# A change to a kernel

A Trainium2 kernel in raw Bass. Each change is traced through the code before it is run; then its result is given, and at the end why.

## The inputs

From the reference program:

~~~python
kernel_name = 'mk_vit_tower_d1_tok_img4096_r4_6351e1'
~~~

The reference program's inputs, by name, type and shape:

~~~text
x: float32 [32, 128, 64, 2]
L0_tok_log_dt: float32 [128]
L0_tok_B: float32 [128, 64, 2]
L0_tok_inv_A_real: float32 [128, 64]
L0_tok_A_imag: float32 [128, 64]
L0_attn_weight: float32 [1024, 1024]
L0_attn_bias: float32 [1024]
L0_ffn_W: float32 [1024, 1024]
L0_ffn_b: float32 [1024]
L0_ffn_A: float32 [4, 8, 1024]
L0_ffn_Bm: float32 [4, 1024, 8]
L0_ffn_Wr: float32 [4, 1024]
~~~

## The kernel

This version passes the check below. Parts that the changes do not touch are left out, as marked.

~~~python
from contextlib import ExitStack
from math import factorial, log, pi
import concourse.bass as bass
from concourse import mybir
F32 = mybir.dt.float32
F32R = mybir.dt.float32r
F16 = mybir.dt.float16
BF16 = mybir.dt.bfloat16
U32 = mybir.dt.uint32
ALU = mybir.AluOpType
ACT = mybir.ActivationFunctionType
AX = mybir.AxisListType
P = 128
C, H, N = 32, 128, 64
L = 1024
E, R = 4, 8
ER = E * R
G = ER + E
KB = L // P
HT = 8
TT = HT * C
TILES = H // HT
SUB = TT // P
HS = P // C
KL = 3 * ER + 2
HALF = L // 2
XSCALE = 256.0
WSCALE = 2.0 ** 14
LORA_SCALE = 2.0
EPS = 1e-5
MAGIC = 1.5 * 2.0 ** 23
TWO_PI_HI = 6.28125
TWO_PI_LO = 2 * pi - TWO_PI_HI
TURN_HI = 0.15915493667125702
TURN_LO = 1 / (2 * pi) - TURN_HI
LN2 = log(2)
LN2_HI = 0.693359375
LN2_LO = LN2 - LN2_HI
EXPS = 14
NOT_SIGN = 0x7FFFFFFF
EXPONENT = 0x7F800000
ROOT = 2.0 ** 64
SPLITS = (0, 1, 2, 3, 4, 5, 8, 6, 9, 7, 10, 11, 12, 13, 14, 15)
BELOW_PI = 3.1415925
BELOW_TWO_PI = 6.283185
NA = KB + 2
PRE = EXPS + 40
def at_least(engine, semaphore, value):
    if isinstance(value, int) and value <= 0:
        return
    engine.wait_ge(semaphore, value)
def program(nc, x, log_dt, B, inv_A_real, A_imag, attn_w, attn_b, ffn_w, ffn_b, lora_a, lora_b,
            gate_w, out):
    with ExitStack() as ctx:
        def sb(name, shape, dt=F32):
            return ctx.enter_context(nc.sbuf_tensor(name, shape, dt))
        def sem(name):
            return ctx.enter_context(nc.semaphore(name))
# ... lines 59 to 96 left out
        result = sb("result", [P, SUB, L])
        junk = sb("junk", [P, L], BF16)
        stat_1 = sb("stat_1", [P, 8])
        stat_2 = sb("stat_2", [P, 8])
# ... lines 101 to 112 left out
        def by_token(buffer, part):
            return buffer.bitcast(F16).rearrange("p (s l) -> p s l", s=2)[:, part, :]
        def x1_part(part, first=False):
            return (x2[:, 1, :] if first else x1[:, :]).bitcast(F16).rearrange("p (s k t) -> p s k t", s=2, k=KB)[:, part, :, :]
        def x2_part(i, part):
            return x2[:, i, :].bitcast(F16).rearrange("p (s k t) -> p s k t", s=2, k=KB)[:, part, :, :]
        ps_g1 = ctx.enter_context(nc.psum_tensor("ps_g1", [P, 2, HALF], F32))
        ps_g2 = ctx.enter_context(nc.psum_tensor("ps_g2", [P, 2, HALF], F32))
        ps_a = ctx.enter_context(nc.psum_tensor("ps_a", [P, 2, HALF], F32))
        ps_x = ctx.enter_context(nc.psum_tensor("ps_x", [P, HALF], F32))
        ps_p = ctx.enter_context(nc.psum_tensor("ps_p", [P, HALF], F32))
        def whole(ps):
            return ps[:, :, :].rearrange("p a b -> p (a b)")
        s_const = sem("constants_ready")
        s_small = sem("small_inputs_loaded")
# ... lines 128 to 135 left out
        s_wload = [sem(f"weight_block_loaded_{n}") for n in range(2 * KB)]
        s_wg = sem("lora_a_loaded")
        s_wgn = sem("lora_a_loaded_for_norm")
        s_norm = sem("weight_squares_summed")
        s_rows = sem("weight_row_squares_summed")
        s_diag = sem("weight_norms_read")
        s_top = sem("weight_top_over_blocks")
        s_wall = sem("weight_top_over_partitions")
        s_wt = sem("attn_weight_block_transposed")
        s_wf, s_wf_0 = sem("ffn_weight_transposed"), sem("first_ffn_rows_transposed")
        s_power = sem("weight_power_done")
        s_whi = sem("weight_hi_done")
        s_wlo = sem("weight_lo_done")
        s_wg_t = sem("lora_a_transposed")
        s_wg_hi = sem("lora_a_hi_done")
        s_wg_lo = sem("lora_a_lo_done")
        s_lb = sem("lora_b_loaded")
        s_lbn = sem("lora_b_split")
        s_lbt = sem("lora_b_transposed")
# ... lines 155 to 170 left out
        s_ssq1, s_ssq2 = sem("square_sum1_ready"), sem("square_sum2_ready")
        s_log1, s_log2 = sem("log_var1_ready"), sem("log_var2_ready")
        s_y1, s_y2 = sem("rstd_guess1_ready"), sem("rstd_guess2_ready")
# ... lines 174 to 197 left out
        def raw_block(n):
            return attn_slots[n] if n < KB else stage[:, n - KB, :]
        def attn_columns(n, part, ks):
            return (wa_hi, wa_lo)[part][:, ks, n * P:(n + 1) * P]
        def attn_pieces(n):
            ps = (ps_g1, ps_g2, ps_g1, ps_g2, ps_g2, None, ps_g2, None)[n]
            if ps is None:
                return [(ps_x[:, :], slice(0, 4)), (ps_p[:, :], slice(4, KB))]
            return [(whole(ps), slice(0, KB))]
        def ffn_split(n, part):
            if n < KB + 3:
                return by_token((h2_tok[:, 1, :], result[:, 0, :], result[:, 1, :])[n - KB], part)
            return by_token(stage[:, n - KB - 2, :], part)
        def ffn_columns(n, part):
            return (wf_hi, wf_lo)[part][:, :, (n - KB) * P:(n - KB + 1) * P]
        def split_done(n):
            return SPLITS.index(n) + 1
        area = {"y": y[:, :], "x1_tok": x1_tok[:, :], "params": params[:, :], "x1": x1[:, :],
                "m": m[:, :, :, :].rearrange("p a b c -> p (a b c)"),
                "h_tok": h_tok[:, :, :].rearrange("p a b -> p (a b)"),
                "m_im": m_im[:, :, :].rearrange("p a b -> p (a b)")}
        used = dict.fromkeys(area, 0)
        def scratch(where, *shape):
            n = 1
            for k in shape:
                n *= k
            a = area[where][:, used[where]:used[where] + n]
            used[where] += n
            assert used[where] <= area[where].shape[1], where
            if len(shape) == 3:
                return a.rearrange("p (a b c) -> p a b c", b=shape[1], c=shape[2])
            return a if len(shape) == 1 else a.rearrange("p (a b) -> p a b", b=shape[-1])
        exps = scratch("params", 2 + 5 * N)
        ldt, ia = exps[:, 0:1], exps[:, 1:1 + N]
# ... lines 232 to 253 left out
        def after(t, i):
            return (t, 1) if i == 0 else (t + 1, 0)
        def before(t, i):
            return (t - 1, 1) if i == 0 else (t, 0)
        def columns(T, i):
            return bass.ds(T * HT + HS * i, HS)
        block = ctx.enter_context(nc.Block())
        @block.sync
        def _(sp):
            for dst, src in ((ldt, log_dt.rearrange("(h a) -> h a", a=1)), (ia, inv_A_real), (ai, A_imag),
                             (bb, B)):
                sp.dma_start(dst, src).then_inc(s_small, 16)
            def load_x(T):
                at_least(sp, s_xt, T)
                for i in range(SUB):
                    for twice in range(2):
                        sp.dma_start(x_raw[:, i, twice, :], x_rows[columns(T, i), :, :]).then_inc(s_x, 16)
            def turn_weights(first, end):
                for n in range(first, end):
                    for part, ready in enumerate((s_whi, s_wlo)):
                        sp.wait_ge(ready, split_done(n))
                        sp.dma_start_transpose(ffn_columns(n, part), ffn_split(n, part))\
                            .then_inc(s_wf_0 if n == KB else s_wf, 16)
            def turn_x1(t, i):
                first = (t, i) == (0, 1)
                if first:
                    sp.wait_ge(s_wt, 5)
                else:
                    at_least(sp, s_g1, 2 * t + i)
                sp.wait_ge(s_hi1, 2 * t + i + 1)
                sp.dma_start_transpose(x1_part(0, first), by_token(x1_tok[:, :], 0)).then_inc(s_x1, 16)
                sp.wait_ge(s_lo1, 2 * t + i + 1)
                sp.dma_start_transpose(x1_part(1, first), by_token(x1_tok[:, :], 1)).then_inc(s_x1, 16)
            def turn_x2(t, i):
                if (t, i) == (0, 1):
                    sp.wait_ge(s_g1, 2)
                at_least(sp, s_g2, 2 * t + i - 1)
                sp.wait_ge(s_hi2, 2 * t + i + 1)
                sp.dma_start_transpose(x2_part(i, 0), by_token(x2_tok, 0)).then_inc(s_x2, 16)
                sp.wait_ge(s_lo2, 2 * t + i + 1)
                sp.dma_start_transpose(x2_part(i, 1), by_token(x2_tok, 1)).then_inc(s_x2, 16)
            def store(t, i):
                sp.wait_ge(s_result, 2 * t + i + 1)
                for q in range(HS):
                    sp.dma_start(out_rows[HT * t + HS * i + q, :, :], result[q * C:(q + 1) * C, i, :])\
                        .then_inc(s_out[i], 16)
            def load_lora_a(rows, landed):
                sp.dma_start(rows[0:ER, :], lora_a.rearrange("e r i -> (e r) i")).then_inc(landed, 16)
                sp.dma_start(rows[ER:G, :], gate_w).then_inc(landed, 16)
# ... lines 303 to 340 left out
            for o in range(2):
                sp.wait_ge(s_result_last, o + 1)
                for q in range(HS if o == 0 else 2):
                    sp.dma_start(out_rows[HT * t + HS + q, :, o * HALF:(o + 1) * HALF],
                                 result[q * C:(q + 1) * C, 1, o * HALF:(o + 1) * HALF]).then_inc(s_out[1], 16)
            sp.wait_ge(s_out[0], 64 * TILES)
            sp.wait_ge(s_out[1], 64 * (TILES - 1) + 128)
        @block.tensor
        def _(pe):
            def turn_x(T):
                pe.wait_ge(s_x, 64 * T + 64)
                at_least(pe, s_xt_sb, T)
                for part in range(2):
                    for i in range(SUB):
                        rows = x_raw[:, i, :, :].rearrange("p d (n r) -> p r (d n)", r=2)[:, part, :]
                        mm = pe.transpose(ps_x[:, part * TT + i * P:part * TT + (i + 1) * P], rows,
                                          ident[:, :])
                mm.then_inc(s_xt, 1)
            def s4(T, i):
                if isinstance(T, int) and (T, i) == (0, 0):
                    pe.wait_ge(s_u_0, 1)
                else:
                    pe.wait_ge(s_u, T + 1)
                pe.wait_ge(s_m, 2 * T + i + 1)
                at_least(pe, s_xn1, 2 * T + i)
                for a in range(KB):
                    for q in range(HS):
                        mm = pe.matmul(ps_a[q * C:(q + 1) * C, a // 4, (a % 4) * P:(a % 4 + 1) * P],
                                       m[:, i, q, a * C:(a + 1) * C], u[:, HS * i + q, :], start=True, stop=True)
                mm.then_inc(s_s4, 1)
            def attn_part(t, i, ks, halves=(0, 1), ps=ps_g1):
                for k in ks:
                    for part, ws in ((0, wa_hi), (0, wa_lo), (1, wa_hi)):
                        for o in halves:
                            mm = pe.matmul(ps[:, o, :], x1_part(part, ps is ps_g2)[:, k, :], ws[:, k, o * HALF:(o + 1) * HALF],
                                           start=k == 0 and part == 0 and ws is wa_hi,
                                           stop=k == KB - 1 and part == 1)
                return mm
            def attn(t, i):
                pe.wait_ge(s_x1, 32 * (2 * t + i + 1))
                at_least(pe, s_h2, 2 * t + i)
                attn_part(t, i, range(KB)).then_inc(s_g1, 1)
            def add_squares(rows, ps_low, ps_high, first, last):
                for k in range(KB):
                    part = rows[:, k * P:(k + 1) * P]
                    mm = pe.matmul((ps_low, ps_high)[k // 4][:, k % 4 * P:(k % 4 + 1) * P], part, part,
                                   start=first and k % 4 == 0, stop=last and k % 4 == 3)
                return mm
            def square_attn(first, end):
                for n in range(first, end):
                    pe.wait_ge(s_wload[n], 16)
                    mm = add_squares(raw_block(n), ps_g2[:, 0, :], ps_g2[:, 1, :], n == 0, n == KB - 1)
                if end == KB:
                    mm.then_inc(s_norm, 1)
            def square_ffn(first, end):
                for n in range(first, end):
                    pe.wait_ge(s_wload[n], 16)
                    add_squares(raw_block(n), ps_x, ps_p, n == KB, False)
            def square_lora_a():
                pe.wait_ge(s_wgn, 32)
                add_squares(wg_norm_rows, ps_x, ps_p, False, True).then_inc(s_norm, 1)
            def turn_weight(n):
                for ps, ks in attn_pieces(n):
                    for k in range(ks.start, ks.stop):
                        mm = pe.transpose(ps[:, (k - ks.start) * P:(k - ks.start + 1) * P],
                                          raw_block(n)[:, k * P:(k + 1) * P], ident[:, :])
                mm.then_inc(s_wt, 1)
            def project(t, i):
                pe.wait_ge(s_x2, 32 * (2 * t + i + 1))
                at_least(pe, s_lora_sb, 2 * t + i)
                x2_hi, x2_lo = x2_part(i, 0), x2_part(i, 1)
                for k in range(KB):
                    pe.matmul(ps_p[:, 0:2 * G], x2_hi[:, k, :], wg[:, k, :, :].rearrange("p a b -> p (a b)"),
                              start=k == 0, stop=False)
                    mm = pe.matmul(ps_p[:, 0:G], x2_lo[:, k, :], wg_hi[:, k, :], start=False, stop=k == KB - 1)
                mm.then_inc(s_proj, 1)
            def ffn_part(t, i, ks):
                if 0 in ks:
                    at_least(pe, s_result, 2 * t + i)
                x2_hi, x2_lo = x2_part(i, 0), x2_part(i, 1)
                for k in ks:
                    for xs, ws in ((x2_hi, wf_hi), (x2_hi, wf_lo), (x2_lo, wf_hi)):
                        for o in range(2):
                            pe.matmul(ps_g2[:, o, :], xs[:, k, :], ws[:, k, o * HALF:(o + 1) * HALF],
                                      start=k == 0 and xs is x2_hi and ws is wf_hi, stop=False)
            def turn_lora(t, i):
                pe.wait_ge(s_soft, 6 * (2 * t + i) + 6)
                pe.transpose(ps_p[0:KL, P:2 * P], lora_split[:, :].bitcast(F32), ident[:, :])\
                    .then_inc(s_lora_t, 1)
            def ffn_end(t, i):
                pe.wait_ge(s_lora_sb, 2 * t + i + 1)
                for o in range(2):
                    mm = pe.matmul(ps_g2[:, o, :], lora_t[:, :], lb[:, o * HALF:(o + 1) * HALF],
                                   start=False, stop=True)
                mm.then_inc(s_g2, 1)
            def turn_lora_a():
                pe.wait_ge(s_wg, 32)
                for k in range(KB):
                    mm = pe.transpose(ps_p[:, k * G:(k + 1) * G], wg_rows[:, k * P:(k + 1) * P], ident[0:G, 0:G])
                mm.then_inc(s_wg_t, 1)
            def turn_lora_b():
                pe.wait_ge(s_lbn, 3)
                pe.wait_ge(s_h2, 1)
                for o in range(2):
                    for j in range(4):
                        mm = pe.transpose(ps_g1[0:KL, o, j * P:(j + 1) * P], lbn[:, 4 * o + j, :].bitcast(F32),
                                          ident[:, :])
                    mm.then_inc(s_lbt, 1)
# ... lines 449 to 454 left out
            square_attn(2, KB)
            turn_x(0)
            pe.wait_ge(s_pre_act, 6)
            for first, dst, ready in ((0, ps_g1, PRE - 1), (N, ps_a, PRE)):
                pe.wait_ge(s_pre_dve, ready)
                for a in range(KB):
                    mm = pe.transpose(dst[:, a // 4, (a % 4) * P:(a % 4 + 1) * P], qn[:, a, first:first + 2 * N],
# ... lines 462 to 465 left out
            pe.wait_ge(s_xt_sb, 1)
            pe.wait_ge(s_pre_act, 3)
            square_ffn(KB, KB + 2)
            pe.wait_ge(s_diag, 1)
            turn_weight(1)
            pe.wait_ge(s_q, 2)
            s4(0, 0)
            square_ffn(KB + 2, KB + 4)
            square_lora_a()
            pe.wait_ge(s_wlo, split_done(0))
            turn_weight(2)
            pe.wait_ge(s_wlo, split_done(1))
            turn_weight(3)
            pe.wait_ge(s_wlo, split_done(3))
            turn_weight(4)
            pe.wait_ge(s_diag, 2)
            turn_weight(5)
            pe.wait_ge(s_wlo, split_done(4))
            turn_weight(6)
            pe.wait_ge(s_x1, 32)
            attn_part(0, 0, range(0, 4), (0,))
            s4(0, 1)
            pe.wait_ge(s_wlo, split_done(5))
            turn_weight(7)
            attn_part(0, 0, range(4, KB), (0,))
            pe.wait_ge(s_wlo, split_done(7))
            attn_part(0, 0, range(KB), (1,)).then_inc(s_g1, 1)
            turn_x(1)
            turn_lora_a()
            pe.wait_ge(s_x1, 64)
            attn_part(0, 1, range(KB), ps=ps_g2).then_inc(s_g1, 1)
            turn_lora_b()
            pe.wait_ge(s_wg_hi, 1)
            pe.wait_ge(s_wg_lo, 1)
            project(0, 0)
            pe.wait_ge(s_lb_sb, 2)
            pe.wait_ge(s_wf_0, 32)
            pe.wait_ge(s_wf, 32 * (KB - 1))
            pe.wait_ge(s_h2, 2)
            def ffn(t, i):
                ffn_part(t, i, range(0, 6))
                turn_lora(t, i)
                ffn_part(t, i, range(6, KB))
                ffn_end(t, i)
            def step(t, i):
                b = before(t, i)
                s4(*after(t, i))
                attn(t, i)
                project(*b)
                ffn(*b)
            ffn(0, 0)
            s4(1, 0)
            project(0, 1)
            ffn(0, 1)
            turn_x(2)
            s4(1, 1)
            attn(1, 0)
            step(1, 1)
            with pe.Fori(2, TILES - 1) as t:
                turn_x(t + 1)
                step(t, 0)
                step(t, 1)
            t = TILES - 1
            step(t, 0)
            attn(t, 1)
            project(t, 0)
            ffn_part(t, 0, range(0, 6))
            turn_lora(t, 0)
            ffn_part(t, 0, range(6, KB))
            ffn_end(t, 0)
            project(t, 1)
            pe.wait_ge(s_h2, 2 * TILES)
            for o in range(2):
                cols = slice(o * HALF, (o + 1) * HALF)
                for k in range(KB):
                    if (o, k) == (0, 6):
                        turn_lora(t, 1)
                    for part, ws in ((0, wf_hi), (0, wf_lo), (1, wf_hi)):
                        pe.matmul(ps_g1[:, o, :], x2_part(1, part)[:, k, :], ws[:, k, cols],
                                  start=k == 0 and part == 0 and ws is wf_hi, stop=False)
                pe.wait_ge(s_lora_sb, 2 * TILES)
                pe.matmul(ps_g1[:, o, :], lora_t[:, :], lb[:, cols], start=False, stop=True).then_inc(s_g2_last, 1)
        @block.scalar
        def _(act):
            def copy_x(T):
                act.wait_ge(s_xt, T + 1)
                at_least(act, s_terms, 4 * T)
                act.activation(x_t[:, :, :].rearrange("p a b -> p (a b)"), ps_x[:, :], ACT.Copy)\
                    .then_inc(s_xt_sb, 1)
            def phases(T):
                at_least(act, s_frac, T)
                for k in range(HT):
                    a = act.activation(phase[:, k, :], steps_b[:, :], ACT.Identity,
                                       scale=z_turn[:, bass.ds(T * HT + k, 1)], bias=quarter[:, :])
                a.then_inc(s_quarter, 1)
            def first_decays(half):
                for k in range(HS * half, HS * half + HS):
                    a = act.activation(decay[:, k, :], steps_b[:, :], ACT.Exp, scale=z_re[:, k:k + 1])
                a.then_inc((s_decay_0, s_decay)[half], 1)
            def decays(T):
                act.wait_ge(s_u, T)
                for k in range(HT):
                    a = act.activation(decay[:, k, :], steps_b[:, :], ACT.Exp,
                                       scale=z_re[:, bass.ds(T * HT + k, 1)])
                a.then_inc(s_decay, 1)
            def sines(T):
                act.wait_ge(s_frac, T + 1)
                act.activation(turn[:, :, :], turn[:, :, :], ACT.Sin, scale=-BELOW_TWO_PI).then_inc(s_sin, 1)
                act.preload_act_table_set("natural_log_exp_and_others")
            def square_1(T, i):
                act.wait_ge(s_nm1, 2 * T + i + 1)
                act.activation(junk[:, :], whole(ps_a), ACT.Square, bias=stat_1[:, 1:2],
                               accum_out=stat_1[:, 2:3]).then_inc(s_ssq1, 1)
            def square_2(t, i):
                act.wait_ge(s_nm2, 2 * t + i + 1)
                act.activation(junk[:, :], h2_tok[:, i, :], ACT.Square, bias=stat_2[:, 1:2],
                               accum_out=stat_2[:, 2:3]).then_inc(s_ssq2, 1)
            def rstd_guess(T, i, stat, ready, log, done):
                act.wait_ge(ready, 2 * T + i + 1)
                act.activation(stat[:, 3:4], stat[:, 2:3], ACT.Ln, bias=eps[:, :], scale=1 / L).then_inc(log, 1)
                act.wait_ge(log, 2 * T + i + 1)
                act.activation(stat[:, 4:5], stat[:, 3:4], ACT.Exp, scale=-0.5).then_inc(done, 1)
            def high_1(T, i):
                act.wait_ge(s_xn1, 2 * T + i + 1)
                at_least(act, s_x1, 32 * (2 * T + i))
                act.activation(by_token(x1_tok[:, :], 0), y[:, :], ACT.Copy).then_inc(s_hi1, 1)
            def high_2(t, i):
                act.wait_ge(s_xn2, 2 * t + i + 1)
                at_least(act, s_x2, 32 * (2 * t + i))
                act.activation(by_token(x2_tok, 0), xn[:, :], ACT.Copy).then_inc(s_hi2, 1)
            def gate_exp(t, i):
                act.wait_ge(s_soft, 6 * (2 * t + i) + 2)
                act.activation(gates[:, :], proj[:, ER:G], ACT.Exp, scale=unscale[:, 1:2], bias=stat_g[:, 1:2],
                               accum_out=stat_g[:, 2:3]).then_inc(s_gexp, 1)
            def square_rows(*blocks):
                for n in blocks:
                    act.wait_ge(s_wload[n], 16)
                    at_least(act, s_rows, n - KB - KB // 2)
                    act.activation(junk[:, :], raw_block(n), ACT.Square,
                                   accum_out=norms[:, n - KB:n - KB + 1]).then_inc(s_rows, 1)
            def attn_hi(*blocks):
                for n in blocks:
                    act.wait_ge(s_power, 5)
                    act.wait_ge(s_wt, n + 1)
                    for ps, ks in attn_pieces(n):
                        a = act.activation(attn_columns(n, 0, ks), ps.rearrange("p (k o) -> p k o", o=P), ACT.Copy,
                                           scale=scale[:, 0:1])
                    a.then_inc(s_whi, 1)
            def ffn_hi(*blocks):
                for n in blocks:
                    act.wait_ge(s_power, 10)
                    if n < KB + 3:
                        act.wait_ge(s_wt, (2, 6, 7)[n - KB])
                    else:
                        act.wait_ge(s_wlo, split_done(n - 2))
                    act.activation(ffn_split(n, 0), raw_block(n), ACT.Copy, scale=scale[:, 1:2]).then_inc(s_whi, 1)
            act.preload_act_table_set("exp_and_others")
            act.wait_ge(s_fill, 1)
            act.wait_ge(s_small, 64)
            act.wait_ge(s_pre_dve, EXPS + 1)
            act.activation(th, zr[:, 0, :], ACT.Tanh, scale=0.5).then_inc(s_pre_act, 1)
            act.activation(ex, zr[:, 0, :], ACT.Exp).then_inc(s_pre_act, 1)
            act.wait_ge(s_pre_pe, 1)
            act.activation(z_re[:, :], ps_p[:, 0:P], ACT.Copy).then_inc(s_pre_act, 1)
# ... lines 630 to 656 left out
            attn_hi(0, 1)
            square_1(0, 0)
            rstd_guess(0, 0, stat_1, s_ssq1, s_log1, s_y1)
            square_rows(12, 13)
            high_1(0, 0)
            attn_hi(2, 3)
            square_rows(14, 15)
            attn_hi(4, 5)
            ffn_hi(8)
            attn_hi(6)
            ffn_hi(9)
            attn_hi(7)
            act.wait_ge(s_rows, KB // 2)
            square_1(0, 1)
            rstd_guess(0, 1, stat_1, s_ssq1, s_log1, s_y1)
            ffn_hi(10)
            high_1(0, 1)
            ffn_hi(11, 12, 13)
            copy_x(1)
            square_2(0, 0)
            rstd_guess(0, 0, stat_2, s_ssq2, s_log2, s_y2)
            ffn_hi(14)
            act.wait_ge(s_wlo, split_done(8))
            high_2(0, 0)
            ffn_hi(15)
            act.wait_ge(s_wg_t, 1)
            act.activation(wg_hi, ps_p[:, 0:KB * G].rearrange("p (k o) -> p k o", o=G), ACT.Copy,
                           scale=scale[:, 1:2]).then_inc(s_wg_hi, 1)
            phases(1)
            square_2(0, 1)
            rstd_guess(0, 1, stat_2, s_ssq2, s_log2, s_y2)
            for o in range(2):
                act.wait_ge(s_lbt, o + 1)
                act.activation(lb[:, o * HALF:(o + 1) * HALF], ps_g1[0:KL, o, :], ACT.Copy).then_inc(s_lb_sb, 1)
            gate_exp(0, 0)
            high_2(0, 1)
            decays(1)
            sines(1)
            square_1(1, 0)
            rstd_guess(1, 0, stat_1, s_ssq1, s_log1, s_y1)
            gate_exp(0, 1)
            high_1(1, 0)
            phases(2)
            decays(2)
            copy_x(2)
            def step(t, i, waves):
                n = after(t, i)
                square_1(*n)
                rstd_guess(*n, stat_1, s_ssq1, s_log1, s_y1)
                high_1(*n)
                if waves:
                    sines(t + 1)
                square_2(t, i)
                rstd_guess(t, i, stat_2, s_ssq2, s_log2, s_y2)
                gate_exp(*before(t, i))
                high_2(t, i)
            square_1(1, 1)
            rstd_guess(1, 1, stat_1, s_ssq1, s_log1, s_y1)
            high_1(1, 1)
            sines(2)
            square_2(1, 0)
            rstd_guess(1, 0, stat_2, s_ssq2, s_log2, s_y2)
            high_2(1, 0)
            step(1, 1, False)
            with act.Fori(2, TILES - 1) as t:
                phases(t + 1)
                decays(t + 1)
                copy_x(t + 1)
                step(t, 0, True)
                step(t, 1, False)
            t = TILES - 1
            step(t, 0, False)
            square_2(t, 1)
            rstd_guess(t, 1, stat_2, s_ssq2, s_log2, s_y2)
            gate_exp(t, 0)
            high_2(t, 1)
            gate_exp(t, 1)
            act.wait_ge(s_result_last, 2)
            for q in range(2, HS):
# ... lines 736 to 747 left out
            def top_over_partitions(k):
                pool.wait_ge(s_top, k + 1)
                pool.partition_all_reduce(top[:, k, 1:2], top[:, k, 0:1], P, bass.bass_isa.ReduceOp.max)\
                    .then_inc(s_wall, 1)
# ... lines 752 to 754 left out
        def _(dve):
            done = [0]
            def link(op, *args, **kwargs):
                at_least(dve, s_pre_dve, done[0])
                done[0] += 1
                op(*args, **kwargs).then_inc(s_pre_dve, 1)
            def tt(o, a, b, op):
                link(dve.tensor_tensor, o, a, b, op)
# ... lines 763 to 836 left out
            assert done[0] == PRE
            def round_turns(T):
                dve.wait_ge(s_quarter, T + 1)
                dve.tensor_scalar(turn[:, :, :], phase[:, :, :], MAGIC, MAGIC, ALU.add, ALU.subtract)\
                    .then_inc(s_round, 1)
                dve.wait_ge(s_round, T + 1)
                dve.tensor_tensor(turn[:, :, :], turn[:, :, :], phase[:, :, :], ALU.subtract).then_inc(s_frac, 1)
            def make_u(T):
                dve.wait_ge(s_sin, T + 1)
                dve.wait_ge(s_decay, T + 1)
                at_least(dve, s_s4, 2 * T)
                dve.tensor_tensor(u[:, :, :], decay[:, :, :], turn[:, :, :], ALU.mult).then_inc(s_u, 1)
            def make_first_u(half):
                heads = slice(HS * half, HS * half + HS)
                dve.wait_ge(s_sin, 1)
                dve.wait_ge((s_decay_0, s_decay)[half], 1)
                dve.tensor_tensor(u[:, heads, :], decay[:, heads, :], turn[:, heads, :], ALU.mult)\
                    .then_inc((s_u_0, s_u)[half], 1)
            def make_m(T, i):
                J = 2 * T + i
                dve.wait_ge(s_xt_sb, T + 1)
                at_least(dve, s_s4, J - 1)
                if isinstance(T, int):
                    at_least(dve, s_m, J)
                for part, dst in enumerate((m[:, i, :, :], m_im[:, :, :])):
                    c = x_t[:, part, i * P:(i + 1) * P].rearrange("p (h c) -> p h c", h=HS)\
                        .unsqueeze(2).broadcast_to((P, HS, KB, C))
                    f = (q1, q2)[part][:, :, columns(T, i)].rearrange("p a h -> p h a")\
                        .unsqueeze(3).broadcast_to((P, HS, KB, C))
                    if isinstance(T, int) and J == 0:
                        dve.wait_ge(s_q, part + 1)
                    dve.tensor_tensor(dst.rearrange("p h (a c) -> p h a c", a=KB), c, f, ALU.mult)\
                        .then_inc(s_terms, 1)
                dve.wait_ge(s_terms, 2 * J + 2)
                dve.tensor_tensor(m[:, i, :, :], m[:, i, :, :], m_im[:, :, :], ALU.add).then_inc(s_m, 1)
            def keep_h(T, i):
                J = 2 * T + i
                dve.wait_ge(s_s4, J + 1)
                dve.scalar_tensor_tensor(out=h_tok[:, i, :], in0=whole(ps_a), scalar=1.0, in1=bias_bc[:, :],
                                         op0=ALU.mult, op1=ALU.add, accum_out=stat_1[:, 0:1]).then_inc(s_htok, 1)
                dve.wait_ge(s_htok, J + 1)
                dve.tensor_scalar(stat_1[:, 1:2], stat_1[:, 0:1], -1 / L, bias_stat[:, 3:4], ALU.mult, ALU.add)\
                    .then_inc(s_nm1, 1)
# ... lines 880 to 891 left out
            def normalise_1(T, i):
                J = 2 * T + i
                newton(J, stat_1, s_y1, s_nw1)
                at_least(dve, s_lo1, J)
                dve.tensor_scalar(y[:, :], whole(ps_a), stat_1[:, 1:2], stat_1[:, 7:8],
                                  ALU.add, ALU.mult).then_inc(s_xn1, 1)
            def low_1(T, i):
                dve.wait_ge(s_hi1, 2 * T + i + 1)
                at_least(dve, s_x1, 32 * (2 * T + i))
                dve.tensor_tensor(by_token(x1_tok[:, :], 1), y[:, :], by_token(x1_tok[:, :], 0), ALU.subtract)\
                    .then_inc(s_lo1, 1)
            def keep_h2(t, i, ps=ps_g1):
                j = 2 * t + i
                dve.wait_ge(s_g1, j + 1)
                at_least(dve, s_result, j - 1)
                dve.scalar_tensor_tensor(out=h2_tok[:, i, :], in0=whole(ps), scalar=unscale[:, 0:1],
                                         in1=h_tok[:, i, :], op0=ALU.mult, op1=ALU.add,
                                         accum_out=stat_2[:, 0:1]).then_inc(s_h2, 1)
                dve.wait_ge(s_h2, j + 1)
                dve.tensor_scalar(stat_2[:, 1:2], stat_2[:, 0:1], -1 / L, None, ALU.mult).then_inc(s_nm2, 1)
            def normalise_2(t, i):
                j = 2 * t + i
                newton(j, stat_2, s_y2, s_nw2)
                at_least(dve, s_lo2, j)
                dve.tensor_scalar(xn[:, :], h2_tok[:, i, :], stat_2[:, 1:2], stat_2[:, 7:8], ALU.add, ALU.mult)\
                    .then_inc(s_xn2, 1)
            def low_2(t, i):
                dve.wait_ge(s_hi2, 2 * t + i + 1)
                at_least(dve, s_x2, 32 * (2 * t + i))
                dve.tensor_tensor(by_token(x2_tok, 1), xn[:, :], by_token(x2_tok, 0), ALU.subtract)\
                    .then_inc(s_lo2, 1)
            def gate_begin(t, i):
                k = 6 * (2 * t + i)
                dve.wait_ge(s_proj, 2 * t + i + 1)
                dve.tensor_copy(proj[:, :], ps_p[:, 0:G]).then_inc(s_proj_sum, 1)
                dve.wait_ge(s_proj_sum, 2 * (2 * t + i) + 1)
                dve.tensor_tensor(proj[:, :], proj[:, :], ps_p[:, G:2 * G], ALU.add).then_inc(s_proj_sum, 1)
                dve.wait_ge(s_proj_sum, 2 * (2 * t + i) + 2)
                dve.tensor_reduce(stat_g[:, 0:1], proj[:, ER:G], AX.X, ALU.max).then_inc(s_soft, 1)
                dve.wait_ge(s_soft, k + 1)
                dve.tensor_scalar(stat_g[:, 1:2], stat_g[:, 0:1], unscale[:, 1:2], -1.0, ALU.mult, ALU.mult)\
                    .then_inc(s_soft, 1)
            def gate_end(t, i):
                k = 6 * (2 * t + i)
                dve.wait_ge(s_gexp, 2 * t + i + 1)
                dve.reciprocal(stat_g[:, 3:4], stat_g[:, 2:3]).then_inc(s_soft, 1)
                dve.wait_ge(s_soft, k + 3)
                dve.scalar_tensor_tensor(out=lora[:, :].rearrange("p (e r) -> p e r", e=E),
                                         in0=proj[:, 0:ER].rearrange("p (e r) -> p e r", e=E),
                                         scalar=stat_g[:, 3:4],
                                         in1=gates[:, :].unsqueeze(2).broadcast_to((P, E, R)), op0=ALU.mult,
                                         op1=ALU.mult).then_inc(s_soft, 1)
                dve.wait_ge(s_soft, k + 4)
                at_least(dve, s_lora_t, 2 * t + i)
                dve.tensor_copy(lora_split[:, 0:2 * ER].rearrange("p (a b) -> p a b", a=2),
                                lora[:, :].unsqueeze(1).broadcast_to((P, 2, ER))).then_inc(s_soft, 1)
                dve.wait_ge(s_soft, k + 5)
                dve.tensor_tensor(lora_split[:, 2 * ER:3 * ER], lora[:, :],
                                  lora_split[:, 0:ER].bitcast(F32), ALU.subtract).then_inc(s_soft, 1)
            def copy_lora(t, i):
                dve.wait_ge(s_lora_t, 2 * t + i + 1)
                at_least(dve, s_g2, 2 * t + i)
                dve.tensor_copy(lora_t[:, :], ps_p[0:KL, P:2 * P]).then_inc(s_lora_sb, 1)
            def finish(t, i):
                dve.wait_ge(s_g2, 2 * t + i + 1)
                at_least(dve, s_out[i], 64 * t)
                dve.scalar_tensor_tensor(out=result[:, i, :], in0=whole(ps_g2), scalar=unscale[:, 1:2],
                                         in1=h2_tok[:, i, :], op0=ALU.mult, op1=ALU.add).then_inc(s_result, 1)
# ... lines 960 to 982 left out
                    .then_inc(s_power, 1)
                dve.wait_ge(s_power, 5 * k + 2)
                dve.reciprocal(sc, pw).then_inc(s_power, 1)
                dve.wait_ge(s_power, 5 * k + 3)
                dve.tensor_scalar(sc, sc, WSCALE / ROOT, None, ALU.mult).then_inc(s_power, 1)
                dve.tensor_scalar(un, pw, ROOT / (WSCALE * XSCALE), None, ALU.mult).then_inc(s_power, 1)
                dve.wait_ge(s_power, 5 * k + 5)
            def attn_lo(*blocks):
                for n in blocks:
                    dve.wait_ge(s_whi, split_done(n))
                    for ps, ks in attn_pieces(n):
                        a = dve.scalar_tensor_tensor(out=attn_columns(n, 1, ks),
                                                     in0=ps.rearrange("p (k o) -> p k o", o=P), scalar=scale[:, 0:1],
                                                     in1=attn_columns(n, 0, ks), op0=ALU.mult, op1=ALU.subtract)
                    a.then_inc(s_wlo, 1)
            def ffn_lo(*blocks):
                for n in blocks:
                    dve.wait_ge(s_whi, split_done(n))
                    dve.scalar_tensor_tensor(out=ffn_split(n, 1), in0=raw_block(n), scalar=scale[:, 1:2],
                                             in1=ffn_split(n, 0), op0=ALU.mult, op1=ALU.subtract).then_inc(s_wlo, 1)
            def finish_last(o):
                cols = slice(o * HALF, (o + 1) * HALF)
                dve.wait_ge(s_g2_last, o + 1)
                at_least(dve, s_out[1], 64 * (TILES - 1))
                dve.scalar_tensor_tensor(out=result[:, 1, cols], in0=ps_g1[:, o, :], scalar=unscale[:, 1:2],
                                         in1=h2_tok[:, 1, cols], op0=ALU.mult, op1=ALU.add)\
                    .then_inc(s_result_last, 1)
            def split_lora_b():
# ... lines 1011 to 1019 left out
                dve.tensor_tensor(lbn[:, :, KL - 1:KL], lbb.unsqueeze(2), lbn[:, :, KL - 2:KL - 1].bitcast(F32),
                                  ALU.subtract).then_inc(s_lbn, 1)
            round_turns(0)
            dve.wait_ge(s_pre_dve, PRE)
            weight_norms(0, [whole(ps_g2)])
# ... lines 1025 to 1031 left out
            dve.wait_ge(s_bias_dve, 2)
            keep_h(0, 0)
            attn_lo(0, 1)
            normalise_1(0, 0)
            low_1(0, 0)
            attn_lo(2, 3)
            dve.wait_ge(s_lo1, 1)
            weight_norms(1, [ps_x[:, :], ps_p[:, :]])
            make_first_u(1)
            split_scales(1)
            attn_lo(4)
            make_m(0, 1)
            attn_lo(5)
            ffn_lo(8)
            attn_lo(6)
            keep_h(0, 1)
            ffn_lo(9)
            attn_lo(7)
            normalise_1(0, 1)
            ffn_lo(10)
            low_1(0, 1)
            ffn_lo(11, 12)
            split_lora_b()
            dve.tensor_scalar(lora_split[:, KL - 2:KL], ones[:, 0:2], scale[:, 1:2], XSCALE, ALU.mult, ALU.mult)\
                .then_inc(s_lbn, 1)
            ffn_lo(13)
            keep_h2(0, 0)
            ffn_lo(14)
            normalise_2(0, 0)
            ffn_lo(15)
            low_2(0, 0)
            dve.wait_ge(s_wg_hi, 1)
            dve.scalar_tensor_tensor(out=wg_lo, in0=ps_p[:, 0:KB * G].rearrange("p (k o) -> p k o", o=G),
                                     scalar=scale[:, 1:2], in1=wg_hi, op0=ALU.mult, op1=ALU.subtract)\
                .then_inc(s_wg_lo, 1)
            make_m(1, 0)
            round_turns(1)
            dve.wait_ge(s_wf_0, 32)
            keep_h2(0, 1, ps_g2)
            gate_begin(0, 0)
            normalise_2(0, 1)
            gate_end(0, 0)
            low_2(0, 1)
            make_u(1)
            copy_lora(0, 0)
            make_m(1, 1)
            finish(0, 0)
            keep_h(1, 0)
            gate_begin(0, 1)
            normalise_1(1, 0)
            gate_end(0, 1)
            low_1(1, 0)
            copy_lora(0, 1)
            def step(t, i, following, waves):
                n, b = after(t, i), before(t, i)
                finish(t - 1, i)
                keep_h(*n)
                if following:
                    make_m(t + 1, i)
                normalise_1(*n)
                if waves:
                    round_turns(t + 1)
                low_1(*n)
                if waves:
                    make_u(t + 1)
                keep_h2(t, i)
                gate_begin(*b)
                normalise_2(t, i)
                gate_end(*b)
                low_2(t, i)
                copy_lora(*b)
            finish(0, 1)
            keep_h(1, 1)
            make_m(2, 0)
            normalise_1(1, 1)
            round_turns(2)
            low_1(1, 1)
            make_u(2)
            keep_h2(1, 0)
            normalise_2(1, 0)
            low_2(1, 0)
            keep_h(2, 0)
            make_m(2, 1)
            normalise_1(2, 0)
            low_1(2, 0)
            keep_h2(1, 1)
            gate_begin(1, 0)
            normalise_2(1, 1)
            gate_end(1, 0)
            low_2(1, 1)
            copy_lora(1, 0)
            with dve.Fori(2, TILES - 1) as t:
                step(t, 0, True, True)
                step(t, 1, True, False)
            t = TILES - 1
            step(t, 0, False, False)
            finish(t - 1, 1)
            keep_h2(t, 1)
            gate_begin(t, 0)
            normalise_2(t, 1)
            gate_end(t, 0)
            low_2(t, 1)
            copy_lora(t, 0)
            finish(t, 0)
            gate_begin(t, 1)
            gate_end(t, 1)
            copy_lora(t, 1)
            finish_last(0)
            finish_last(1)
_INS = ["x", "L0_tok_log_dt", "L0_tok_B", "L0_tok_inv_A_real", "L0_tok_A_imag", "L0_attn_weight",
        "L0_attn_bias", "L0_ffn_W", "L0_ffn_b", "L0_ffn_A", "L0_ffn_Bm", "L0_ffn_Wr"]
def kernel(**inputs):
    import numpy as np
    import concourse.bacc as bacc
    from concourse.bass_utils import run_bass_kernel_spmd
    nc = bacc.Bacc("TRN2", target_bir_lowering=False, num_devices=1)
    arrays, args = {}, []
    for name in _INS:
        a = np.ascontiguousarray(inputs[name])
        arrays[f"in_{name}"] = a
        args.append(nc.dram_tensor(f"in_{name}", a.shape, mybir.dt.from_np(a.dtype), kind="ExternalInput").ap())
    args.append(nc.dram_tensor("out", (C, H, L), F32, kind="ExternalOutput").ap())
    program(nc, *args)
    result = run_bass_kernel_spmd(nc, [arrays], core_ids=[0])
    return result.results[0]["out"]
~~~

## The check

Each version is built for the chip and then run in the instruction-level simulator with its race detector on. The run must end, and the outputs must be finite and agree with the reference within bounds. A version can fail by a data race, a semaphore race, a deadlock, NaN or inf, wrong values, a read of memory that it has not written, or a refusal by the build. The simulator fills memory that was never written with NaN and refuses most reads of bytes that still belong to an earlier tile.

## Change 1, to the kernel above

~~~diff
--- before.py
+++ after.py
@@ -41,6 +41,7 @@
 EXPONENT = 0x7F800000
 ROOT = 2.0 ** 64
 SPLITS = (0, 1, 2, 3, 4, 5, 8, 6, 9, 7, 10, 11, 12, 13, 14, 15)
+LOWS = (0, 1, 2, 3, 4, 5, 8, 6, 7, 9, 10, 11, 12, 13, 14, 15)
 BELOW_PI = 3.1415925
 BELOW_TWO_PI = 6.283185
 NA = KB + 2
@@ -142,7 +143,8 @@
         s_top = sem("weight_top_over_blocks")
         s_wall = sem("weight_top_over_partitions")
         s_wt = sem("attn_weight_block_transposed")
-        s_wf, s_wf_0 = sem("ffn_weight_transposed"), sem("first_ffn_rows_transposed")
+        s_wf_0 = sem("first_ffn_rows_transposed")
+        s_wf = [sem("ffn_weight_half_0_transposed"), sem("ffn_weight_half_1_transposed")]
         s_power = sem("weight_power_done")
         s_whi = sem("weight_hi_done")
         s_wlo = sem("weight_lo_done")
@@ -210,8 +212,10 @@
             return by_token(stage[:, n - KB - 2, :], part)
         def ffn_columns(n, part):
             return (wf_hi, wf_lo)[part][:, :, (n - KB) * P:(n - KB + 1) * P]
-        def split_done(n):
+        def high_done(n):
             return SPLITS.index(n) + 1
+        def low_done(n):
+            return LOWS.index(n) + 1
         area = {"y": y[:, :], "x1_tok": x1_tok[:, :], "params": params[:, :], "x1": x1[:, :],
                 "m": m[:, :, :, :].rearrange("p a b c -> p (a b c)"),
                 "h_tok": h_tok[:, :, :].rearrange("p a b -> p (a b)"),
@@ -270,10 +274,13 @@
                         sp.dma_start(x_raw[:, i, twice, :], x_rows[columns(T, i), :, :]).then_inc(s_x, 16)
             def turn_weights(first, end):
                 for n in range(first, end):
-                    for part, ready in enumerate((s_whi, s_wlo)):
-                        sp.wait_ge(ready, split_done(n))
+                    for part in range(2):
+                        if part == 0:
+                            sp.wait_ge(s_whi, high_done(n))
+                        else:
+                            sp.wait_ge(s_wlo, low_done(n))
                         sp.dma_start_transpose(ffn_columns(n, part), ffn_split(n, part))\
-                            .then_inc(s_wf_0 if n == KB else s_wf, 16)
+                            .then_inc(s_wf_0 if n == KB else s_wf[n // 4 - 2], 16)
             def turn_x1(t, i):
                 first = (t, i) == (0, 1)
                 if first:
@@ -414,13 +421,13 @@
                               start=k == 0, stop=False)
                     mm = pe.matmul(ps_p[:, 0:G], x2_lo[:, k, :], wg_hi[:, k, :], start=False, stop=k == KB - 1)
                 mm.then_inc(s_proj, 1)
-            def ffn_part(t, i, ks):
+            def ffn_part(t, i, ks, halves=(0, 1)):
                 if 0 in ks:
                     at_least(pe, s_result, 2 * t + i)
                 x2_hi, x2_lo = x2_part(i, 0), x2_part(i, 1)
                 for k in ks:
                     for xs, ws in ((x2_hi, wf_hi), (x2_hi, wf_lo), (x2_lo, wf_hi)):
-                        for o in range(2):
+                        for o in halves:
                             pe.matmul(ps_g2[:, o, :], xs[:, k, :], ws[:, k, o * HALF:(o + 1) * HALF],
                                       start=k == 0 and xs is x2_hi and ws is wf_hi, stop=False)
             def turn_lora(t, i):
@@ -472,23 +479,23 @@
             s4(0, 0)
             square_ffn(KB + 2, KB + 4)
             square_lora_a()
-            pe.wait_ge(s_wlo, split_done(0))
+            pe.wait_ge(s_wlo, low_done(0))
             turn_weight(2)
-            pe.wait_ge(s_wlo, split_done(1))
+            pe.wait_ge(s_wlo, low_done(1))
             turn_weight(3)
-            pe.wait_ge(s_wlo, split_done(3))
+            pe.wait_ge(s_wlo, low_done(3))
             turn_weight(4)
             pe.wait_ge(s_diag, 2)
             turn_weight(5)
-            pe.wait_ge(s_wlo, split_done(4))
+            pe.wait_ge(s_wlo, low_done(4))
             turn_weight(6)
             pe.wait_ge(s_x1, 32)
             attn_part(0, 0, range(0, 4), (0,))
             s4(0, 1)
-            pe.wait_ge(s_wlo, split_done(5))
+            pe.wait_ge(s_wlo, low_done(5))
             turn_weight(7)
             attn_part(0, 0, range(4, KB), (0,))
-            pe.wait_ge(s_wlo, split_done(7))
+            pe.wait_ge(s_wlo, low_done(7))
             attn_part(0, 0, range(KB), (1,)).then_inc(s_g1, 1)
             turn_x(1)
             turn_lora_a()
@@ -500,28 +507,26 @@
             project(0, 0)
             pe.wait_ge(s_lb_sb, 2)
             pe.wait_ge(s_wf_0, 32)
-            pe.wait_ge(s_wf, 32 * (KB - 1))
+            pe.wait_ge(s_wf[0], 96)
             pe.wait_ge(s_h2, 2)
-            def ffn(t, i):
-                ffn_part(t, i, range(0, 6))
-                turn_lora(t, i)
-                ffn_part(t, i, range(6, KB))
-                ffn_end(t, i)
+            ffn_part(0, 0, range(KB), (0,))
+            pe.wait_ge(s_wf[1], 128)
+            ffn_part(0, 0, range(0, 3), (1,))
+            s4(1, 0)
+            ffn_part(0, 0, range(3, 6), (1,))
+            turn_lora(0, 0)
+            ffn_part(0, 0, range(6, KB), (1,))
+            ffn_end(0, 0)
             def step(t, i):
                 b = before(t, i)
                 s4(*after(t, i))
                 attn(t, i)
                 project(*b)
-                ffn(*b)
-            ffn(0, 0)
-            s4(1, 0)
-            project(0, 1)
-            ffn(0, 1)
-            turn_x(2)
-            s4(1, 1)
-            attn(1, 0)
-            step(1, 1)
-            with pe.Fori(2, TILES - 1) as t:
+                ffn_part(*b, range(0, 6))
+                turn_lora(*b)
+                ffn_part(*b, range(6, KB))
+                ffn_end(*b)
+            with pe.Fori(1, TILES - 1) as t:
                 turn_x(t + 1)
                 step(t, 0)
                 step(t, 1)
@@ -617,7 +622,7 @@
                     if n < KB + 3:
                         act.wait_ge(s_wt, (2, 6, 7)[n - KB])
                     else:
-                        act.wait_ge(s_wlo, split_done(n - 2))
+                        act.wait_ge(s_wlo, low_done(n - 2))
                     act.activation(ffn_split(n, 0), raw_block(n), ACT.Copy, scale=scale[:, 1:2]).then_inc(s_whi, 1)
             act.preload_act_table_set("exp_and_others")
             act.wait_ge(s_fill, 1)
@@ -672,33 +677,29 @@
             ffn_hi(10)
             high_1(0, 1)
             ffn_hi(11, 12, 13)
+            phases(1)
             copy_x(1)
+            ffn_hi(14)
             square_2(0, 0)
             rstd_guess(0, 0, stat_2, s_ssq2, s_log2, s_y2)
-            ffn_hi(14)
-            act.wait_ge(s_wlo, split_done(8))
+            ffn_hi(15)
+            act.wait_ge(s_wlo, low_done(8))
             high_2(0, 0)
-            ffn_hi(15)
             act.wait_ge(s_wg_t, 1)
             act.activation(wg_hi, ps_p[:, 0:KB * G].rearrange("p (k o) -> p k o", o=G), ACT.Copy,
                            scale=scale[:, 1:2]).then_inc(s_wg_hi, 1)
-            phases(1)
-            square_2(0, 1)
-            rstd_guess(0, 1, stat_2, s_ssq2, s_log2, s_y2)
+            decays(1)
+            sines(1)
             for o in range(2):
                 act.wait_ge(s_lbt, o + 1)
                 act.activation(lb[:, o * HALF:(o + 1) * HALF], ps_g1[0:KL, o, :], ACT.Copy).then_inc(s_lb_sb, 1)
+            square_2(0, 1)
+            rstd_guess(0, 1, stat_2, s_ssq2, s_log2, s_y2)
             gate_exp(0, 0)
             high_2(0, 1)
-            decays(1)
-            sines(1)
             square_1(1, 0)
             rstd_guess(1, 0, stat_1, s_ssq1, s_log1, s_y1)
-            gate_exp(0, 1)
             high_1(1, 0)
-            phases(2)
-            decays(2)
-            copy_x(2)
             def step(t, i, waves):
                 n = after(t, i)
                 square_1(*n)
@@ -710,15 +711,7 @@
                 rstd_guess(t, i, stat_2, s_ssq2, s_log2, s_y2)
                 gate_exp(*before(t, i))
                 high_2(t, i)
-            square_1(1, 1)
-            rstd_guess(1, 1, stat_1, s_ssq1, s_log1, s_y1)
-            high_1(1, 1)
-            sines(2)
-            square_2(1, 0)
-            rstd_guess(1, 0, stat_2, s_ssq2, s_log2, s_y2)
-            high_2(1, 0)
-            step(1, 1, False)
-            with act.Fori(2, TILES - 1) as t:
+            with act.Fori(1, TILES - 1) as t:
                 phases(t + 1)
                 decays(t + 1)
                 copy_x(t + 1)
@@ -989,7 +982,7 @@
                 dve.wait_ge(s_power, 5 * k + 5)
             def attn_lo(*blocks):
                 for n in blocks:
-                    dve.wait_ge(s_whi, split_done(n))
+                    dve.wait_ge(s_whi, high_done(n))
                     for ps, ks in attn_pieces(n):
                         a = dve.scalar_tensor_tensor(out=attn_columns(n, 1, ks),
                                                      in0=ps.rearrange("p (k o) -> p k o", o=P), scalar=scale[:, 0:1],
@@ -997,7 +990,7 @@
                     a.then_inc(s_wlo, 1)
             def ffn_lo(*blocks):
                 for n in blocks:
-                    dve.wait_ge(s_whi, split_done(n))
+                    dve.wait_ge(s_whi, high_done(n))
                     dve.scalar_tensor_tensor(out=ffn_split(n, 1), in0=raw_block(n), scalar=scale[:, 1:2],
                                              in1=ffn_split(n, 0), op0=ALU.mult, op1=ALU.subtract).then_inc(s_wlo, 1)
             def finish_last(o):
@@ -1045,8 +1038,8 @@
             ffn_lo(8)
             attn_lo(6)
             keep_h(0, 1)
+            attn_lo(7)
             ffn_lo(9)
-            attn_lo(7)
             normalise_1(0, 1)
             ffn_lo(10)
             low_1(0, 1)
@@ -1057,6 +1050,7 @@
             ffn_lo(13)
             keep_h2(0, 0)
             ffn_lo(14)
+            round_turns(1)
             normalise_2(0, 0)
             ffn_lo(15)
             low_2(0, 0)
@@ -1065,23 +1059,18 @@
                                      scalar=scale[:, 1:2], in1=wg_hi, op0=ALU.mult, op1=ALU.subtract)\
                 .then_inc(s_wg_lo, 1)
             make_m(1, 0)
-            round_turns(1)
             dve.wait_ge(s_wf_0, 32)
             keep_h2(0, 1, ps_g2)
             gate_begin(0, 0)
+            make_u(1)
+            gate_end(0, 0)
             normalise_2(0, 1)
-            gate_end(0, 0)
+            make_m(1, 1)
             low_2(0, 1)
-            make_u(1)
+            keep_h(1, 0)
             copy_lora(0, 0)
-            make_m(1, 1)
-            finish(0, 0)
-            keep_h(1, 0)
-            gate_begin(0, 1)
             normalise_1(1, 0)
-            gate_end(0, 1)
             low_1(1, 0)
-            copy_lora(0, 1)
             def step(t, i, following, waves):
                 n, b = after(t, i), before(t, i)
                 finish(t - 1, i)
@@ -1100,27 +1089,7 @@
                 gate_end(*b)
                 low_2(t, i)
                 copy_lora(*b)
-            finish(0, 1)
-            keep_h(1, 1)
-            make_m(2, 0)
-            normalise_1(1, 1)
-            round_turns(2)
-            low_1(1, 1)
-            make_u(2)
-            keep_h2(1, 0)
-            normalise_2(1, 0)
-            low_2(1, 0)
-            keep_h(2, 0)
-            make_m(2, 1)
-            normalise_1(2, 0)
-            low_1(2, 0)
-            keep_h2(1, 1)
-            gate_begin(1, 0)
-            normalise_2(1, 1)
-            gate_end(1, 0)
-            low_2(1, 1)
-            copy_lora(1, 0)
-            with dve.Fori(2, TILES - 1) as t:
+            with dve.Fori(1, TILES - 1) as t:
                 step(t, 0, True, True)
                 step(t, 1, True, False)
             t = TILES - 1
~~~

### Trace

1. The hunks, in order.
- `LOWS` is added; it swaps 7 and 9 against `SPLITS`.
- `s_wf` becomes two semaphores, by output half.
- `split_done` splits into `high_done` (s_whi) and `low_done` (s_wlo).
- `turn_weights` increments `s_wf[n // 4 - 2]`.
- `ffn_part` gains `halves`.
- PE: waits renamed. ffn(0,0) is written out by halves in ps_g2, with s4(1,0) inside it. The peeled tile 1 goes and the loop starts at 1.
- ACT: phases(1), ffn_hi(14), ffn_hi(15), decays(1), sines(1), the lb copies and square_2(0,1) are reordered. The peeled part goes and the loop starts at 1.
- DVE: attn_lo(7) precedes ffn_lo(9). round_turns(1), make_u(1), make_m(1,1) and keep_h(1,0) move. The peeled part goes and the loop starts at 1.

2. Do the orders match the tables? ACT splits 0,1,2,3,4,5,8,6,9,7,10 to 15, which is `SPLITS`. DVE runs attn_lo(0,1), (2,3), 4, 5, ffn_lo(8), attn_lo(6), attn_lo(7), ffn_lo(9), 10, 11, 12, 13, 14, 15, which is `LOWS`. So low_done(8)=7, low_done(6)=8, low_done(7)=9 and low_done(9)=10. `attn_lo(7)` waits s_whi 10; before that ACT needs only s_wt 6 for ffn_hi(9) and s_wt 8 for attn_hi(7), and no low of 9. There is no cycle.

3. Is PSUM still protected by the smaller count? After `pe.wait_ge(s_wlo, low_done(7))`, a value of 9, the lows of blocks 6 (ps_g2) and 7 (ps_x, ps_p) are done. attn_part(0,1) in ps_g2, turn_x(1) in ps_x and turn_lora_a in ps_p all follow it. ffn_lo(9) reads only `stage`, so its absence from the count frees no bank early.

4. The split buffers: ffn_hi(n) for n from 11 writes stage[n-10], the raw data of block n-2. It waits `low_done(n - 2)`: 10 for n=11, 13 for n=14, 14 for n=15. Each value belongs to the right DVE operation.

5. The s_wf counts: n=8 goes to s_wf_0 (32). n=9,10,11 give 96 on s_wf[0]; n=12 to 15 give 128 on s_wf[1]. Columns (n-8)*128 below 512 are half 0, so ffn_part with (0,) reads only blocks 8 to 11. Both waits ask for the full total. The Trainium skill's "DMA: Bandwidth & Descriptors" says that only the full increment means the data has landed, and a total over all DMAs of one semaphore meets that.

6. Accumulation: half 0 starts its own bank at k=0. Half 1 starts its bank at k=0 in range(0, 3), then continues 3 to 5 and 6 to 7. s4(1,0) in between writes ps_a only, and turn_lora writes ps_p. The skill's PSUM page limits the clearing of bits to the written bank, so neither disturbs ps_g2. Each half gets its last term in ffn_end.

7. Can ACT and DVE block each other around blocks 14 and 15? phases(1) waits s_frac 1, which round_turns(0) gives. copy_x(1) waits s_xt 2 and s_terms 4, from turn_x(1) and make_m(0,1). ffn_hi(14) then lets ffn_lo(14) run. round_turns(1) needs s_quarter 2, already given. square_2(0,0) needs s_nm2 1 from keep_h2(0,0), before ffn_lo(14). normalise_2(0,0) then gets its guess, and ffn_hi(15) needs s_wlo 14 from ffn_lo(13). high_2(0,0) needs s_xn2 1. This closes.

8. The second wave: decays(1) waits s_u 1, after both first u halves, and sines(1) waits s_frac 2. The lb copies wait for turn_lora_b, which needs s_lbn 3 and s_h2 1, both earlier on DVE. keep_h2(0,1) waits s_g1 2. gate_begin(0,0) waits project(0,0), which needs s_wg_lo and s_x2 32. make_u(1) has s_sin 2, s_decay 2, s_s4 2. gate_end waits s_gexp 1, behind square_2(0,1), whose s_nm2 2 comes from keep_h2(0,1).

9. s4(1,0) inside ffn(0,0): s_u 2, s_m 3 and s_xn1 2 all come before DVE's keep_h(1,0), which waits s_s4 3. copy_lora(0,0) follows and waits s_lora_t 1, which PE issues after s4(1,0). PE's ffn_end waits s_lora_sb 1. SP needs only s_lo2 2 for turn_x2(0,1), and that precedes keep_h(1,0). No engine waits backwards.

10. First loop trip, t=1.
- PE: turn_x(2) needs s_x 192 and s_xt_sb 2; s4(1,1) needs s_m 4 and s_xn1 3; attn(1,0) needs s_x1 96 and s_h2 2; project(0,1) needs s_x2 64 and s_lora_sb 1; ffn_part needs s_result 1.
- DVE: finish(0,0) needs s_g2 1 and s_out[0] at least 0, which is met at once. Does that free result[:,0] too soon, since split 9 lay there? PE gave s_g2 only after s_wf[0] 96, so the transpose has finished. Block 10 in result[:,1] is covered alike.
- ACT: phases(2) needs s_frac 2, decays(2) s_u 2, copy_x(2) s_xt 3 and s_terms 8 (four make_m calls), sines(2) s_frac 3.

11. The rest of that trip: make_m(2,0) waits s_xt_sb 3 and s_s4 3; make_u(2) waits s_sin 3, s_decay 3, s_s4 4. gate_begin(0,1) waits s_proj 2. gate_exp(0,1) waits s_soft 8, in the same place as in every step. copy_lora(0,1) waits s_lora_t 2 and s_g2 1. Step (1,1) then does finish(0,1), keep_h(2,0) and ffn(1,0).

12. Middle and last: at t=2 each engine enters in the state the old peeled code left: s4(2,0), low_1(2,0), make_m(2,1), copy_lora(1,0), gate_exp(1,0). Trip 14 computes T=15, the last tile; the tail is unchanged. No store or gate is skipped: finish(0,0), finish(0,1) and gate_exp(0,1) moved into steps.

13. Reused buffers: keep_h(1,0) overwrites h_tok[:,0] after keep_h2(0,0). make_m(1,1) overwrites m[:,1] after s_s4 2. normalise_2(0,1) overwrites xn after s_lo2 1. phase is read under s_quarter and overwritten under s_frac. turn is read by make_first_u before DVE's s_power waits in split_scales(1), which come before round_turns(1).

14. What stays open: the aliases of phase, turn, decay, wg_rows and lbn are left out. phases(1) now precedes the s_wg_t wait, and decays(1) precedes the s_lbt waits, so an alias there would be a race. The place of load_x(2) on SP is left out too. turn_x(2) now precedes ffn(0,1), so a load_x(2) queued behind store(0,1) would hang. No printed line shows either.

15. Forecast: every printed count and order closes. The riskiest new access is ffn_part on half 0 of wf before half 1 has landed, closed by `pe.wait_ge(s_wf[0], 96)` with s_wf_0 32. The remaining doubt is an unseen alias, or the unseen SP order. A pass is expected.

Verdict before the run: it passes the check (chance of passing: 69 in 100).

### Result

The version passed the check.

## Why change 1 passed

A near version failed with a data race:

~~~text
RaceCondition: Single-core race (core 0)
READ(result) without proper synchronization with prior op WRITE(result) which is DVE instruction #110, but this READ is only synchronized with DVE instructions through #109. The current op is SDMA packets on HWDGE queue of SP (qSPDynamicHW) engines 0,1,2,3,4,5,6,7,8,9,10,11,12,13,14,15 (#47 on engine 0).
[cut]
~~~

From that version to this one (the hunks that bear on the fault; 4 others are left out):

~~~diff
--- before.py
+++ after.py
@@ -42,4 +42,5 @@
 ROOT = 2.0 ** 64
 SPLITS = (0, 1, 2, 3, 4, 5, 8, 6, 9, 7, 10, 11, 12, 13, 14, 15)
+LOWS = (0, 1, 2, 3, 4, 5, 8, 6, 7, 9, 10, 11, 12, 13, 14, 15)
 BELOW_PI = 3.1415925
 BELOW_TWO_PI = 6.283185
@@ -212,6 +213,8 @@
         def ffn_columns(n, part):
             return (wf_hi, wf_lo)[part][:, :, (n - KB) * P:(n - KB + 1) * P]
-        def split_done(n):
+        def high_done(n):
             return SPLITS.index(n) + 1
+        def low_done(n):
+            return LOWS.index(n) + 1
         area = {"y": y[:, :], "x1_tok": x1_tok[:, :], "params": params[:, :], "x1": x1[:, :],
                 "m": m[:, :, :, :].rearrange("p a b c -> p (a b c)"),
@@ -272,6 +275,9 @@
             def turn_weights(first, end):
                 for n in range(first, end):
-                    for part, ready in enumerate((s_whi, s_wlo)):
-                        sp.wait_ge(ready, split_done(n))
+                    for part in range(2):
+                        if part == 0:
+                            sp.wait_ge(s_whi, high_done(n))
+                        else:
+                            sp.wait_ge(s_wlo, low_done(n))
                         sp.dma_start_transpose(ffn_columns(n, part), ffn_split(n, part))\
                             .then_inc(s_wf_0 if n == KB else s_wf[n // 4 - 2], 16)
@@ -617,5 +623,5 @@
                         act.wait_ge(s_wt, (2, 6, 7)[n - KB])
                     else:
-                        act.wait_ge(s_wlo, split_done(n - 2))
+                        act.wait_ge(s_wlo, low_done(n - 2))
                     act.activation(ffn_split(n, 0), raw_block(n), ACT.Copy, scale=scale[:, 1:2]).then_inc(s_whi, 1)
             act.preload_act_table_set("exp_and_others")
~~~

`s_wlo` counts completed low splits, so each wait value must match the order in which DVE issues them. After the change DVE runs `attn_lo(7)` before `ffn_lo(9)`: block 7 gives the ninth increment and block 9 the tenth. `SPLITS` still describes `s_whi`, where ACT splits 9 before 7. `LOWS` swaps those two, and `sp.wait_ge(s_wlo, low_done(n))` asks for 10 before transposing `ffn_split(9, 1)`, which lies in `result[:, 0, :]`.

The near version took `split_done(9)`, a value of 9, for both semaphores. Its unchanged DVE order reached 9 at `attn_lo(7)`, one operation before the write of the low half of block 9. That fits a READ(result) by the SP queue synchronized through DVE #109 while the write is #110; the block is likely 9, since the message names the buffer and not the block. `act.wait_ge(s_wlo, split_done(n - 2))` for n = 11 was short by the same one, but `high_1(0, 1)` ahead of it already waits for s_xn1 2, which DVE gives after `ffn_lo(9)`. For block 7 the old value 10 only waited longer.

The rule comes from the code and the message: of its producer's operations, a shared counter covers only those at or below its value in the producer's order. Before the change, with `ffn_lo(9)` ahead of `attn_lo(7)`, one table was right for both semaphores.

The trace in hindsight. The forecast was right. Step 2 decided it, by listing the DVE order against `LOWS` and giving low_done(9)=10; step 4 carried that to `ffn_hi(11)`. No step followed the SP read of `result[:, 0, :]` in `turn_weights` itself, the access the near version got wrong. Step 9 is false in "SP needs only s_lo2 2 for turn_x2(0,1)": that call also waits s_g1 2 and s_hi2 2, and both come before keep_h(1,0) blocks, so its conclusion stands. Step 3 is false in "ffn_lo(9) reads only `stage`": it also reads `ffn_split(9, 0)` in `result[:, 0, :]` and `scale`, none of them in PSUM, so it still frees no bank early. Step 2's "ACT needs only" leaves out the s_power waits of `ffn_hi(9)` and `attn_hi(7)`, which `split_scales(1)` and `split_scales(0)` meet earlier on DVE, so there is still no cycle. The other counts recompute as given. Step 14 left the hidden aliases and the place of load_x(2) open; the pass settles both for the simulator, not for the chip.

To carry over. When two producers of one counted handshake stop sharing an order, recompute every wait on each semaphore from its own producer's order, and follow the first swapped index to each consumer, DMA reads and buffer overwrites alike.
